# A change to a kernel

A Trainium2 kernel in raw Bass. Each change is traced through the code before it is run; then its result is given, and at the end why.

## The inputs

From the reference program:

~~~python
kernel_name = 'mk_cond_seq_d4_seqx_r4_5aba22'
~~~

The reference program's inputs, by name, type and shape:

~~~text
x: float32 [8, 256, 256]
cond_1024: float32 [8, 256]
L0_cond_W_ada: float32 [256, 1536]
L0_cond_b_ada: float32 [1536]
L0_cond_Wq: float32 [256, 256]
L0_cond_bq: float32 [256]
L0_cond_Wk: float32 [256, 256]
L0_cond_bk: float32 [256]
L0_cond_Wv: float32 [256, 256]
L0_cond_bv: float32 [256]
L0_cond_Wo: float32 [256, 256]
L0_cond_bo: float32 [256]
L0_cond_W1: float32 [256, 1024]
L0_cond_b1: float32 [1024]
L0_cond_W2: float32 [1024, 256]
L0_cond_b2: float32 [256]
L1_cond_Wqkv: float32 [256, 768]
L1_cond_Wproj: float32 [256, 256]
L1_cond_bproj: float32 [256]
L1_cond_W1: float32 [256, 1024]
L1_cond_b1: float32 [1024]
L1_cond_W2: float32 [1024, 256]
L1_cond_b2: float32 [256]
L1_cond_g1: float32 [256]
L1_cond_be1: float32 [256]
L1_cond_g2: float32 [256]
L1_cond_be2: float32 [256]
L1_cond_Wada: float32 [256, 1536]
L1_cond_bada: float32 [1536]
L2_cond_ln_g: float32 [256]
L2_cond_ln_b: float32 [256]
L2_cond_Wg: float32 [256, 256]
L2_cond_bg: float32 [256]
L2_cond_Wb: float32 [256, 256]
L2_cond_bb: float32 [256]
L2_cond_Wqkv: float32 [768, 256]
L2_cond_bqkv: float32 [768]
L2_cond_Wp: float32 [256, 256]
L2_cond_bp: float32 [256]
L2_cond_W1: float32 [1024, 256]
L2_cond_b1: float32 [1024]
L2_cond_W2: float32 [256, 1024]
L2_cond_b2: float32 [256]
L3_cond_Wqkv: float32 [256, 768]
L3_cond_bqkv: float32 [768]
L3_cond_Wproj: float32 [256, 256]
L3_cond_bproj: float32 [256]
L3_cond_W1: float32 [256, 1024]
L3_cond_b1: float32 [1024]
L3_cond_W2: float32 [1024, 256]
L3_cond_b2: float32 [256]
L3_cond_Wt: float32 [256, 1536]
L3_cond_bt: float32 [1536]
L3_cond_g1: float32 [256]
L3_cond_be1: float32 [256]
L3_cond_g2: float32 [256]
L3_cond_be2: float32 [256]
~~~

## The kernel

This version passes the check below. Parts that the changes do not touch are left out, as marked.

~~~python
from contextlib import ExitStack
import numpy as np
import concourse.bass as bass
from concourse import mybir
P = 128
B, N, D, H, FF = 8, 256, 256, 16, 1024
HD = D // H
T = N // P
KT = D // P
FT = FF // P
PAIRS = H // 2
GROUPS = 4
LAYERS = 4
STEPS = LAYERS * B
HAS_MLP = (True, True, False, True)
# ... lines 16 to 20 left out
KB = 3 * 2 * HD
# ... lines 22 to 45 left out
class Step:
    def __init__(self, off, reg=None):
        self.off, self.reg = off, reg
        self.layer, self.par = off // B, off % 2
    def back(self, n):
        return Step(self.off - n, self.reg)
    def ahead(self, n):
        return Step(self.off + n, self.reg)
    @property
    def exists(self):
        return self.reg is not None or 0 <= self.off < STEPS
    @property
# ... lines 58 to 63 stand in the diff
            return value
        assert value > 0
        return self.reg * per + value
    def count(self, per, c):
        return self._value(self.off, per, c)
    def mlp(self, per, c):
        return self._value(self.off - (B if self.layer > 2 else 0), per, c)
def cond_seq_blocks(nc, x, cond_t, vecs, rows, ada, weights, out):
    par_dram = nc.dram_tensor("par_dram", (LAYERS, B, NPAR, D), F32).ap()
    qk_dram = nc.dram_tensor("qk_dram", (2, 4, 2 * HD, PAIRS, N), F32).ap()
    with ExitStack() as ctx:
        def sb(name, shape, dt=F32):
            return ctx.enter_context(nc.sbuf_tensor(name, shape, dt))
        def sem(name):
            return ctx.enter_context(nc.semaphore(name))
        x_sb = sb("x_sb", [P, B, T, D])
        w_sb = [sb(f"w_sb{i}", [P, WCOLS]) for i in range(2)]
        ada_sb = sb("ada_sb", [P, KT, ADA])
        vec = sb("vec", [P, NVEC])
        cond_sb = sb("cond_sb", [P, KT, B])
# ... lines 84 to 93 stand in the diff
        v_aug = [sb(f"v_aug{i}", [P, T, H, 2 * HD]) for i in range(2)]
        xn1 = sb("xn1", [P, T, D])
        xn2 = sb("xn2", [P, T, D])
        ht1 = sb("ht1", [P, KT, N])
        ht2 = sb("ht2", [P, KT, N])
        q_hi, q_lo, k_hi, k_lo = (sb(n, [P, KT, N]) for n in ("q_hi", "q_lo", "k_hi", "k_lo"))
# ... lines 100 to 103 left out
        o_sb = [sb(f"o_sb{i}", [P, N]) for i in range(2)]
        rec = sb("rec", [P, T, 4])
        bv_scaled = sb("bv_scaled", [P, KT])
# ... lines 107 to 114 stand in the diff
        rstd = sb("rstd", [P, 2, T])
        eps_c = sb("eps_c", [P, T])
        half_c = sb("half_c", [P, T])
# ... lines 118 to 121 left out
        dense = [ctx.enter_context(nc.psum_tensor(f"dense{i}", [P, 512], F32)) for i in range(2)]
        s_bank = [ctx.enter_context(nc.psum_tensor(f"s_bank{i}", [P, 512], F32)) for i in range(2)]
        st_bank = [ctx.enter_context(nc.psum_tensor(f"st_bank{i}", [P, 512], F32)) for i in range(2)]
        o_bank = [ctx.enter_context(nc.psum_tensor(f"o_bank{i}", [P, 512], F32)) for i in range(2)]
        cond_ld, vec_ld, row_ld, ada_ld, w_ld = (sem(n) for n in ("cond_ld", "vec_ld", "row_ld", "ada_ld", "w_ld"))
        w_ld = [w_ld, sem("w_ld1"), sem("w_ld2"), sem("w_ld3")]
        x_ld = [sem(f"x_ld{i}") for i in range(3)]
        consts, cleared, stacks_filled = sem("consts"), sem("cleared"), sem("stacks_filled")
        silu_exp, silu_chain, silu_done = sem("silu_exp"), sem("silu_chain"), sem("silu_done")
        mod_ps, mod_chain, mod_done, par_st = sem("mod_ps"), sem("mod_chain"), sem("mod_done"), sem("par_st")
        par_ld = sem("par_ld")
        ln1_stats, ln1_mv, ln1_veps, ln1_rstd, xn1_done = (
            sem(n) for n in ("ln1_stats", "ln1_mv", "ln1_veps", "ln1_rstd", "xn1_done"))
        ln2_stats, ln2_mv, ln2_veps, ln2_rstd, xn2_done = (
            sem(n) for n in ("ln2_stats", "ln2_mv", "ln2_veps", "ln2_rstd", "xn2_done"))
        ht1_ps, ht1_sb, q_ps, k_ps, v_ps = (sem(n) for n in ("ht1_ps", "ht1_sb", "q_ps", "k_ps", "v_ps"))
        q_hi_sb, q_lo_sb, k_hi_sb, k_lo_sb, v_sb = (
            sem(n) for n in ("q_hi_sb", "q_lo_sb", "k_hi_sb", "k_lo_sb", "v_sb"))
        qk_spill, stack_ld = sem("qk_spill"), sem("stack_ld")
        s_ps, s_max, max_hi, max_lo, max_ps, max_sb, max_ld = (
            sem(n) for n in ("s_ps", "s_max", "max_hi", "max_lo", "max_ps", "max_sb", "max_ld"))
        st_ps, p_sb, o_ps, o_copy, ot_ps, rec_sb, ao_sb = (
# ... lines 144 to 149 stand in the diff
        def col(l, name, i):
            c = VECS[l, name][0] + i
            return vec[:, c:c + 1]
        def w_qkv(l, kt, c0, c1):
            return w_sb[l % 2][:, O_QKV + kt * 3 * D + c0:O_QKV + kt * 3 * D + c1]
        def w_o(l, kt):
            return w_sb[l % 2][:, O_O + kt * D:O_O + (kt + 1) * D]
        def w_1(l, kt, j):
            return w_sb[l % 2][:, O_1 + kt * FF + j * P:O_1 + kt * FF + (j + 1) * P]
        def w_2(l, j):
            return w_sb[l % 2][:, O_2 + j * D:O_2 + (j + 1) * D]
        def wait(eng, s, value):
            if not isinstance(value, int) or value > 0:
                eng.wait_ge(s, value)
        def run_steps(eng, step, boundary):
            for l in range(LAYERS):
                step(Step(l * B))
                boundary(l)
                first = 1 if 0 < l < LAYERS - 1 else 3
# ... lines 169 to 175 left out
        def split3(ap):
            return ap.rearrange("p (a n) -> p a n", a=2)
        block = ctx.enter_context(nc.Block())
        @block.sync
        def _(sp):
            sp.dma_start(cond_sb[:], cond_t).then_inc(cond_ld, 16)
            sp.dma_start(vec[:], vecs).then_inc(vec_ld, 16)
            sp.dma_start(x_sb[:, 0], x[0].rearrange("(t p) d -> p t d", p=P)).then_inc(x_ld[0], 16)
            sp.dma_start(ada_sb[:], ada[0]).then_inc(ada_ld, 16)
            sp.dma_start(row_in[:], rows[0].partition_broadcast(B)).then_inc(row_ld, 16)
            sp.dma_start(w_sb[0][:], weights[0]).then_inc(w_ld[0], 16)
            sp.dma_start(x_sb[:, 1], x[1].rearrange("(t p) d -> p t d", p=P)).then_inc(x_ld[1], 16)
            for t in range(T):
                sp.dma_start(x_sb[:, 2:B, t], x[2:B].rearrange("b (t p) d -> t p b d", p=P)[t]).then_inc(x_ld[2], 16)
            def store_rows(l):
                sp.wait_ge(mod_done, l + 1)
                sp.dma_start(par_dram[l], row_out[:]).then_inc(par_st, 16)
            def next_modulation(l):
                if l < LAYERS:
                    sp.wait_ge(mod_done, l)
                    n = 1 if l == 2 else 3
                    sp.dma_start(ada_sb[:, :, 0:n * 2 * D], ada[l]).then_inc(ada_ld, 16)
                    sp.dma_start(row_in[:], rows[l].partition_broadcast(B)).then_inc(row_ld, 16)
            def spill_and_stack(a):
                for part, tile, ready in ((0, q_hi, q_hi_sb), (1, q_lo, q_lo_sb), (2, k_hi, k_hi_sb), (3, k_lo, k_lo_sb)):
                    wait(sp, ready, a.count(1, 1))
                    dst = qk_dram[a.par, part].rearrange("r (t j) n -> j r t n", j=4)
                    sp.dma_start(dst, tile[:]).then_inc(qk_spill, 16)
                wait(sp, qk_spill, a.count(64, 64))
                for quad, part in enumerate((0, 0, 1)):
                    for e in range(2):
                        r0 = quad * 2 * HD + e * HD
                        src = qk_dram[a.par, part, e * HD:(e + 1) * HD]
# ... lines 209 to 213 left out
            def max_rows(g, half):
                wait(sp, max_sb, g.count(2, half + 1))
                h0 = half * H // 2
                for part in range(2):
                    dst = q_stack[g.par][KB + part:KB + part + 1, h0:h0 + H // 2, :]
                    src = max_t[half][part * H // 2:(part + 1) * H // 2, :]
                    sp.dma_start(dst, src).then_inc(max_ld, 16)
            def step(g):
                a, done = g.ahead(1), g.back(2)
                max_rows(g, 0)
                sp.wait_ge(par_st, 16 * (g.layer + 1))
                src = par_dram[g.layer].rearrange("b r d -> b (r d)")[bass.ds(g.seq, 1) if g.reg is not None else slice(g.seq, g.seq + 1)]
                sp.dma_start(par_sb[g.par][:].rearrange("p r d -> p (r d)"),
                             src.rearrange("b n -> (b n)").partition_broadcast(P)).then_inc(par_ld, 16)
# ... lines 228 to 232 left out
            def store(c):
                b = c.seq
                if c.reg is None:
                    sp.dma_start(out[b].rearrange("(t p) d -> p t d", p=P), x_sb[:, b]).then_inc(out_st, 16)
                else:
                    dst = out[bass.ds(b, 1)].rearrange("b (t p) d -> p (b t) d", p=P)
                    sp.dma_start(dst, x_sb[:, bass.ds(b, 1)].rearrange("p b t d -> p (b t) d")).then_inc(out_st, 16)
            def boundary(l):
                if l + 1 < LAYERS:
                    wait(sp, x2_done, Step(l * B - 1).count(1, 1))
                    wait(sp, proj_ps, Step(l * B - 1).count(1, 1))
                    sp.wait_ge(mod_done, l + 1)
# ... lines 245 to 253 left out
            for i in (Step(STEPS - 2), Step(STEPS - 1)):
                sp.wait_ge(x2_done, i.count(1, 1))
                store(i)
            sp.wait_ge(out_st, 16 * B)
        @block.gpsimd
        def _(pool):
# ... lines 260 to 273 left out
            pool.wait_ge(consts, 2)
            def power(i, which, mv_s, veps_s, rstd_s):
                wait(pool, mv_s, i.count(1, 1))
# ... lines 277 to 315 stand in the diff
                        for t in range(KT):
                            ins = nc.scalar.activation(dst[:, t].bitcast(F32R), src[:, t], ACT.Identity,
                                                       bias=col(l, which, t))
# ... lines 319 to 335 stand in the diff
                        ins = nc.scalar.activation(dst, src[:, t], ACT.Identity)
                    elif l == 2:
                        ins = nc.scalar.activation(dst, src[:, t], ACT.Identity, scale=D ** -0.5, bias=bv_scaled[:, t:t + 1])
                    else:
                        ins = nc.scalar.activation(dst, src[:, t], ACT.Identity, bias=col(l, "bv", t))
                ins.then_inc(aot_sb, 1)
            def gelus(c):
                l = c.layer
# ... lines 344 to 350 stand in the diff
            def exps(g):
                l = g.layer
                for p in range(PAIRS):
                    if p % 2 == 0:
                        wait(act, o_ps, g.count(4, p // 2 - 1) if p >= 4 else g.count(4, p // 2 + 3 - 4))
                    for kt in range(T):
                        wait(act, st_ps, g.count(16, 2 * p + kt + 1))
                        q0 = P if CAUSAL[l] and kt else 0
                        src = split3(st_bank[kt][:])[:, :, q0:N]
                        nc.scalar.activation(probs[p % 4][:, kt, :, q0:N], src, ACT.Exp,
# ... lines 361 to 380 stand in the diff
            for s in range(2):
                nc.vector.memset(q_stack[s][:], 0.0).then_inc(stacks_filled, 1)
                nc.vector.memset(k_stack[s][:], 1.0).then_inc(stacks_filled, 1)
                nc.vector.memset(v_aug[s][:], 1.0).then_inc(stacks_filled, 1)
            dve.wait_ge(silu_exp, 1)
            nc.vector.tensor_scalar(silu_t[:], silu_t[:], 1.0, None, ALU.add).then_inc(silu_chain, 1)
# ... lines 387 to 389 left out
            nc.vector.tensor_tensor(silu_sb[:], cond_sb[:], silu_t[:], ALU.mult).then_inc(silu_done, 1)
# ... lines 391 to 395 left out
            def modulation(l):
# ... lines 397 to 410 left out
                else:
                    for ln in range(2):
                        for t in range(KT):
                            i = 4 * ln + t
                            v0 = 6 * ln + t
                            shift, scale = cols[:, i], cols[:, i + KT]
                            fac, add = mod[:, l, ln, 0, t], mod[:, l, ln, 1, t]
# ... lines 418 to 427 left out
                if l == 2:
# ... lines 429 to 434 left out
                    nc.vector.tensor_tensor(row_out[:, 3], row_t[:, 0], row_t[:, 1], ALU.add).then_inc(mod_done, 1)
                else:
                    link(nc.vector.tensor_tensor(row_out[:, 0], r[:, 0], row_in[:, 0], ALU.add))
                    link(nc.vector.tensor_tensor(row_out[:, 2], r[:, 1], row_in[:, 2], ALU.add))
                    nc.vector.tensor_tensor(row_out[:, 1], row_out[:, 0], row_in[:, 1], ALU.mult)
# ... lines 440 to 446 stand in the diff
                ins.then_inc(s, 1)
            def norm_mv(which, s):
                for t in range(T):
                    ins = nc.vector.bn_aggr(mv[:, which, t], stats[:, which, t])
                ins.then_inc(s, 1)
            def normalize(i, which, rstd_s, dst, s):
                wait(dve, rstd_s, i.count(1, 1))
                for t in range(T):
                    ins = nc.vector.tensor_scalar(dst[:, t], x_of(i)[:, t], mv[:, which, t, 0:1], rstd[:, which, t:t + 1],
                                                  ALU.subtract, ALU.mult)
                ins.then_inc(s, 1)
# ... lines 458 to 464 stand in the diff
                wait(dve, ht1_ps, i.count(1, 0))
                normalize(i, 0, ln1_rstd, xn1, xn1_done)
            def score_max(g, j):
                p, qt = j // 2, j % 2
                wait(dve, s_ps, g.count(16, j + 1))
                bank = s_bank[(j + (j >= 8)) % 2]
                k1 = P if CAUSAL[g.layer] and qt == 0 else N
                nc.vector.tensor_reduce(neg_max[:, qt, 2 * p:2 * p + 2], split3(bank[:])[:, :, 0:k1], AX.X, ALU.max,
                                        negate=True).then_inc(s_max, 1)
            def max_split(g, half):
                h0 = half * H // 2
                hi = max_parts[:, half, :, 0]
                lo = max_parts[:, half, :, 1]
                src = neg_max[:, :, h0:h0 + H // 2]
                wait(dve, max_ps, g.count(2, half + 1 - 2))
                wait(dve, s_max, g.count(16, 8 * half + 8))
                nc.vector.tensor_copy(hi.bitcast(F32R), src).then_inc(max_hi, 1)
                wait(dve, max_hi, g.count(2, half + 1))
                nc.vector.tensor_tensor(lo.bitcast(F32R), src, hi, ALU.subtract).then_inc(max_lo, 1)
            def max_copy(g, half):
# ... lines 485 to 501 stand in the diff
                wait(dve, ready, a.count(1, 1))
                src = split3(dense[bank][:])
                if QKV_BIAS[l]:
                    for t in range(KT):
                        ins = nc.vector.scalar_tensor_tensor(dst[:, t].bitcast(F32R), src[:, t], col(l, which, t), hi[:, t],
                                                             ALU.add, ALU.subtract)
                else:
                    ins = nc.vector.tensor_tensor(dst[:].bitcast(F32R), src, hi[:], ALU.subtract)
                ins.then_inc(s, 1)
            def times_gate(c, src, row, s):
# ... lines 512 to 538 stand in the diff
                nc.vector.tensor_copy(o_sb[q % 2][:], o_bank[q % 2][:, 0:N]).then_inc(o_copy, 1)
            def out_norm(g, q):
                wait(dve, ot_ps, g.count(4, q + 1))
                o4 = o_bank[q % 2][:, N:2 * N].rearrange("p (t h d) -> p t h d", t=T, h=4)
                wait(dve, ao_sb, g.count(4, q))
                nc.vector.reciprocal(rec[:], o4[:, :, :, HD]).then_inc(rec_sb, 1)
                wait(dve, rec_sb, g.count(4, q + 1))
                if q == 0:
                    wait(dve, aot_ps, g.count(1, 0))
                dst = ao[:, :, 4 * HD * q:4 * HD * (q + 1)].rearrange("p t (h d) -> p t h d", h=4)
# ... lines 549 to 625 stand in the diff
            last = Step(STEPS - 1)
            first_residual(last)
            wait(dve, x1_done, last.count(1, 1))
            norm_stats(last, 1, ln2_stats)
# ... lines 630 to 636 stand in the diff
            mm, tr = nc.tensor.matmul, nc.tensor.transpose
            def modulation(l):
                pe.wait_ge(ada_ld, 16 * (l + 1))
                pe.wait_ge(cond_ld, 16)
                pe.wait_ge(silu_done, 1)
                cs = silu_sb if l in (1, 3) else cond_sb
                chunks = [k * 2 + t for k in ((0, 1) if l == 2 else (0, 1, 3, 4)) for t in range(KT)]
                for i, ch in enumerate(chunks):
                    for kt in range(KT):
                        ins = mm(dense[1][:, i * B:(i + 1) * B], ada_cols(l, kt, ch * P, (ch + 1) * P), cs[:, kt],
                                 start=kt == 0, stop=kt == KT - 1)
                ins.then_inc(mod_ps, 1)
                for i, ch in enumerate((0, 1) if l == 2 else (2, 5)):
                    for kt in range(KT):
                        ins = mm(dense[0][0:B, i * D:(i + 1) * D], cs[:, kt], ada_cols(l, kt, ch * D, (ch + 1) * D),
                                 start=kt == 0, stop=kt == KT - 1)
                ins.then_inc(mod_ps, 1)
            def ada_cols(l, kt, c0, c1):
                return ada_sb[:, kt, c0:c1]
            def transposed(bank, src, ready):
                for t in range(T):
                    for kt in range(KT):
                        ins = tr(bank[:, kt * N + t * P:kt * N + (t + 1) * P], src[:, t, kt * P:(kt + 1) * P], ident[:])
# ... lines 660 to 673 stand in the diff
                    for kt in range(KT):
                        c0 = which * D + t * P
                        ins = mm(dense[bank][:, t * N:(t + 1) * N], w_qkv(a.layer, kt, c0, c0 + P), ht1[:, kt],
                                 start=kt == 0, stop=kt == KT - 1)
# ... lines 678 to 730 stand in the diff
                    pos = j + (j >= 8)
                    if j == 0:
# ... lines 733 to 742 left out
                    bank = s_bank[pos % 2]
# ... lines 744 to 752 left out
            def max_turn(g, half):
                wait(pe, max_lo, g.count(2, half + 1))
                wait(pe, s_max, g.count(16, 7 if half == 0 else 16))
                for qt in range(T):
                    ins = tr(s_bank[half % 2][0:H, qt * P:(qt + 1) * P],
                             max_parts[:, half, qt].rearrange("p a h -> p (a h)"), ident[:])
                ins.then_inc(max_ps, 1)
            def score_t(g, *pairs):
                for p in pairs:
# ... lines 762 to 765 left out
                    for kt in range(T):
# ... lines 767 to 769 left out
                        bank = split3(st_bank[kt][:])
                        ins = mm(bank[:, :, q0:N], k_stack[g.par][0:KM, p, kt * P:(kt + 1) * P].bitcast(F32R),
                                 q_stack[g.par][0:KM, 2 * p:2 * p + 2, q0:N].bitcast(F32R), start=True, stop=not causal)
                        if causal:
                            ins = mm(bank[:, :, kt * P:(kt + 1) * P], ident_b[:], mask_k[:], start=False, stop=True)
# ... lines 775 to 781 stand in the diff
                    for j in range(4):
                        pr = probs[(2 * q + j // 2) % 4]
                        ins = mm(o_bank[q % 2][32 * j:32 * j + 32, q0:N], v_aug[g.par][:, kt, 4 * q + j, :],
                                 pr[:, kt, j % 2, q0:N], start=kt == 0, stop=kt == T - 1)
                ins.then_inc(o_ps, 1)
            def out_turn(g, q):
                wait(pe, o_copy, g.count(4, q + 1))
                for t in range(T):
                    ins = tr(o_bank[q % 2][:, N + t * P:N + (t + 1) * P], o_sb[q % 2][:, t * P:(t + 1) * P], ident[:])
                ins.then_inc(ot_ps, 1)
# ... lines 792 to 850 stand in the diff
                    pe.wait_ge(v_sb, l * B + 2)
                    pe.wait_ge(k_lo_sb, l * B + 2)
                    if l and HAS_MLP[l - 1]:
                        pe.wait_ge(gelu_sb, Step(l * B - 1).mlp(4, 4))
                    modulation(l + 1)
                    pe.wait_ge(mod_done, l + 2)
            pe.wait_ge(consts, 6)
            modulation(0)
            pe.wait_ge(mod_done, 1)
            first = Step(0)
# ... lines 861 to 876 stand in the diff
        return w.reshape(-1, P, w.shape[1]).transpose(1, 0, 2)
    def L(l, name):
# ... lines 879 to 925 left out
~~~

## The check

Each version is built for the chip and then run in the instruction-level simulator with its race detector on. The run must end, and the outputs must be finite and agree with the reference within bounds. A version can fail by a data race, a semaphore race, a deadlock, NaN or inf, wrong values, a read of memory that it has not written, or a refusal by the build. The simulator fills memory that was never written with NaN and refuses most reads of bytes that still belong to an earlier tile. The race detector takes semaphore waits and drains, with what follows from them, as order. Queue order serves between TensorE's matmuls and transposes, except in the row-tile case below; on another engine it does not order a compute instruction's write after an earlier compute instruction's read, whatever the distance. It also counts as data races, when nothing orders them, two engines on one PSUM bank and 32-partition quadrant, reads included; two matmuls from different row tiles of one tiling mode into one bank and quadrant; and two Pool instructions in which different Q7 cores both read or both write the same 16 partitions, the cores being counted from each operand's start partition. A wait on an engine's compute instruction covers its earlier compute instructions. Most reads of SBUF or PSUM bytes last written under another tensor's name are refused, padding included.

## Change 1, to the kernel above

~~~diff
--- before.py
+++ after.py
@@ -58,6 +58,9 @@
     def seq(self):
         b = self.off % B
         return b if self.reg is None else self.reg + b
+    @property
+    def wrapped_seq(self):
+        return self.seq if self.reg is None else (self.reg + self.off % B) % B
     def _value(self, first, per, c):
         value = first * per + c
         if self.reg is None:
@@ -84,10 +87,10 @@
         silu_sb = sb("silu_sb", [P, KT, B])
         silu_t = sb("silu_t", [P, KT, B])
         mod = sb("mod", [P, LAYERS, 2, 2, KT, B])
+        mod_now = sb("mod_now", [P, 2, 2, KT, 1])
         mod_t = sb("mod_t", [P, KT, B])
         row_in = sb("row_in", [B, NROW, D])
         row_out = sb("row_out", [B, NPAR, D])
-        row_t = sb("row_t", [B, 2, D])
         par_sb = [sb(f"par_sb{i}", [P, NPAR, D]) for i in range(2)]
         q_stack = [sb(f"q_stack{i}", [P, H, N]) for i in range(2)]
         k_stack = [sb(f"k_stack{i}", [P, PAIRS, N]) for i in range(2)]
@@ -107,8 +110,9 @@
         ao = sb("ao", [P, T, D])
         ao_t = sb("ao_t", [P, KT, N])
         hid = sb("hid", [P, FT, N])
-        xg = sb("xg", [P, T, D])
+        xg = [sb(f"xg{i}", [P, T, D]) for i in range(2)]
         prod = sb("prod", [P, T, D])
+        row_t = prod[0:B]
         stats = sb("stats", [P, 2, T, 6])
         mv = sb("mv", [P, 2, T, 2])
         veps = sb("veps", [P, 2, T])
@@ -144,6 +148,7 @@
             sem(n) for n in ("st_ps", "p_sb", "o_ps", "o_copy", "ot_ps", "rec_sb", "ao_sb"))
         aot_ps, aot_sb, proj_ps, prod1, xg1, x1_done = (
             sem(n) for n in ("aot_ps", "aot_sb", "proj_ps", "prod1", "xg1", "x1_done"))
+        mod1_now, mod2_now = sem("mod1_now"), sem("mod2_now")
         ht2_ps, ht2_sb, w1_ps, gelu_sb, w2_ps, prod2, xg2, x2_done = (
             sem(n) for n in ("ht2_ps", "ht2_sb", "w1_ps", "gelu_sb", "w2_ps", "prod2", "xg2", "x2_done"))
         out_st = sem("out_st")
@@ -277,39 +282,46 @@
                 nc.gpsimd.tensor_tensor(veps[:, which, :], mv[:, which, :, 1], eps_c[:], ALU.add).then_inc(veps_s, 1)
                 wait(pool, veps_s, i.count(1, 1))
                 nc.gpsimd.tensor_tensor(rstd[:, which, :], veps[:, which, :], half_c[:], ALU.pow).then_inc(rstd_s, 1)
-            def addend(c, row, s):
+            def addend(c, which, s):
                 sl = x_sb[:, bass.ds(c.seq, 1)] if c.reg is not None else x_sb[:, c.seq:c.seq + 1]
-                for t in range(T):
-                    ins = nc.gpsimd.tensor_tensor(xg[:, t:t + 1, :], sl[:, 0, t:t + 1], par_sb[c.par][:, row:row + 1, :], ALU.add)
-                ins.then_inc(s, 1)
+                row = 2 * which + 1
+                nc.gpsimd.tensor_tensor(xg[which][:], sl[:, 0], par_sb[c.par][:, row:row + 1, :].to_broadcast([P, T, D]),
+                                        ALU.add).then_inc(s, 1)
+            def pick(i, norm, s):
+                m = mod[:, i.layer, norm]
+                src = m[:, :, :, bass.ds(i.seq, 1)] if i.reg is not None else m[:, :, :, i.seq:i.seq + 1]
+                nc.gpsimd.tensor_copy(mod_now[:, norm], src).then_inc(s, 1)
             def step(g):
-                c, a = g.back(1), g.ahead(1)
+                c, a, n = g.back(1), g.ahead(1), g.ahead(2)
+                if a.exists:
+                    pool.wait_ge(mod_done, a.layer + 1)
+                    pick(a, 0, mod1_now)
                 if c.exists:
-                    wait(pool, x2_done, c.count(1, 0))
-                    wait(pool, par_ld, c.count(16, 16))
-                if a.exists:
-                    power(a, 0, ln1_mv, ln1_veps, ln1_rstd)
-                if c.exists:
-                    addends(c)
-            def addends(c):
-                addend(c, 1, xg1)
-                power(c, 1, ln2_mv, ln2_veps, ln2_rstd)
-                addend(c, 3, xg2)
+                    power(c, 1, ln2_mv, ln2_veps, ln2_rstd)
+                    if c.layer != 2:
+                        pick(c, 1, mod2_now)
+                    addend(c, 1, xg2)
+                wait(pool, par_ld, g.count(16, 16))
+                if n.exists:
+                    power(n, 0, ln1_mv, ln1_veps, ln1_rstd)
+                addend(g, 0, xg1)
             power(Step(0), 0, ln1_mv, ln1_veps, ln1_rstd)
+            pool.wait_ge(mod_done, 1)
+            pick(Step(0), 0, mod1_now)
+            power(Step(1), 0, ln1_mv, ln1_veps, ln1_rstd)
             run_steps(pool, step, lambda l: None)
-            step_last = Step(STEPS - 1)
-            wait(pool, x2_done, step_last.count(1, 0))
-            wait(pool, par_ld, step_last.count(16, 16))
-            addends(step_last)
+            last = Step(STEPS - 1)
+            power(last, 1, ln2_mv, ln2_veps, ln2_rstd)
+            pick(last, 1, mod2_now)
+            addend(last, 1, xg2)
         @block.scalar
         def _(act):
             act.wait_ge(cond_ld, 16)
             nc.scalar.activation(silu_t[:], cond_sb[:], ACT.Exp, scale=-1.0).then_inc(silu_exp, 1)
             def hi_parts(a):
                 l = a.layer
-                for which, ps, bank, dst, done, spilled in (
-                        ("bq", q_ps, 0, q_hi, q_hi_sb, qk_spill), ("bk", k_ps, 1, k_hi, k_hi_sb, qk_spill)):
-                    wait(act, spilled, a.count(64, 0))
+                for which, ps, bank, dst, done in (("bq", q_ps, 0, q_hi, q_hi_sb), ("bk", k_ps, 1, k_hi, k_hi_sb)):
+                    wait(act, qk_spill, a.count(64, 0))
                     wait(act, ps, a.count(1, 1))
                     src = split3(dense[bank][:])
                     if QKV_BIAS[l]:
@@ -319,17 +331,33 @@
                     else:
                         ins = nc.scalar.activation(dst[:].bitcast(F32R), src, ACT.Identity)
                     ins.then_inc(done, 1)
+            def value_copy(a):
                 wait(act, v_ps, a.count(1, 1))
                 wait(act, o_ps, a.count(4, 4 - 2 * 4))
                 if a.off < 2:
                     act.wait_ge(stacks_filled, 6)
                 src = dense[0][:].rearrange("p (t h d) -> p t h d", t=T, h=H)
                 nc.scalar.activation(v_aug[a.par][:, :, :, 0:HD], src, ACT.Copy).then_inc(v_sb, 1)
+            def modulate(i, norm, bank, ready, v, dst, done):
+                wait(act, ready, v)
+                src = split3(bank[:])
+                m = mod_now[:, norm]
+                for t in range(KT):
+                    ins = nc.scalar.activation(dst[:, t], src[:, t], ACT.Identity, scale=m[:, 0, t], bias=m[:, 1, t])
+                ins.then_inc(done, 1)
+            def modulate1(a):
+                wait(act, v_ps, a.count(1, 0))
+                wait(act, mod1_now, a.count(1, 1))
+                modulate(a, 0, o_bank[1], ht1_ps, a.count(1, 1), ht1, ht1_sb)
+            def modulate2(c):
+                wait(act, w1_ps, c.mlp(4, 0))
+                wait(act, mod2_now, c.mlp(1, 1))
+                modulate(c, 1, o_bank[1], ht2_ps, c.mlp(1, 1), ht2, ht2_sb)
             def ao_transposed(c):
                 l = c.layer
                 wait(act, aot_ps, c.count(1, 1))
                 wait(act, proj_ps, c.count(1, 0))
-                src = split3(dense[1][:])
+                src = split3(o_bank[0][:])
                 for t in range(KT):
                     dst = ao_t[:, t]
                     if l == 1:
@@ -344,7 +372,7 @@
                 wait(act, w2_ps, c.mlp(1, 0))
                 for i in range(FT // 2):
                     wait(act, w1_ps, c.mlp(4, i + 1))
-                    src = split3(dense[i % 2][:])
+                    src = split3(dense[(i + 1) % 2][:])
                     for k in range(2):
                         ins = nc.scalar.activation(hid[:, 2 * i + k], src[:, k], ACT.Gelu, bias=col(l, "b1", 2 * i + k))
                     ins.then_inc(gelu_sb, 1)
@@ -361,20 +389,28 @@
                                              scale=SCORE_SCALE[l]).then_inc(p_sb, 1)
             def step(g):
                 c, a = g.back(1), g.ahead(1)
-                if c.exists:
-                    ao_transposed(c)
-                if a.exists:
+                mlp = c.exists and HAS_MLP[c.layer]
+                if a.exists:
+                    modulate1(a)
                     hi_parts(a)
-                if c.exists and HAS_MLP[c.layer]:
+                if mlp:
+                    modulate2(c)
+                if a.exists:
+                    value_copy(a)
+                if mlp:
                     gelus(c)
                 exps(g)
+                ao_transposed(g)
             act.wait_ge(vec_ld, 16)
             nc.scalar.activation(bv_scaled[:], vec[:, VECS[2, "bv"][0]:VECS[2, "bv"][0] + KT], ACT.Copy,
                                  scale=D ** -0.5).then_inc(silu_exp, 1)
             act.wait_ge(silu_exp, 2)
-            hi_parts(Step(0))
+            first = Step(0)
+            modulate1(first)
+            hi_parts(first)
+            value_copy(first)
             run_steps(act, step, lambda l: None)
-            ao_transposed(Step(STEPS - 1))
+            modulate2(Step(STEPS - 1))
             gelus(Step(STEPS - 1))
         @block.vector
         def _(dve):
@@ -440,7 +476,7 @@
                     nc.vector.tensor_tensor(row_out[:, 3], row_out[:, 2], row_in[:, 3], ALU.mult).then_inc(mod_done, 1)
                 dve.wait_ge(mod_done, l + 1)
             def x_of(i):
-                return x_sb[:, bass.ds(i.seq, 1)][:, 0] if i.reg is not None else x_sb[:, i.seq]
+                return x_sb[:, bass.ds(i.wrapped_seq, 1)][:, 0] if i.reg is not None else x_sb[:, i.seq]
             def norm_stats(i, which, s):
                 for t in range(T):
                     ins = nc.vector.bn_stats(stats[:, which, t], x_of(i)[:, t])
@@ -458,7 +494,7 @@
             def ln1_a(i):
                 if i.layer == 0:
                     for q in range(3):
-                        if i.reg is not None or q <= min(i.off, 2):
+                        if q <= min(i.off, 2):
                             dve.wait_ge(x_ld[q], 32 if q == 2 else 16)
                 norm_stats(i, 0, ln1_stats)
             def ln1_c(i):
@@ -485,17 +521,6 @@
                 wait(dve, max_ps, g.count(2, half + 1))
                 wait(dve, max_ld, g.count(64, 32 * half + 32 - 64))
                 nc.vector.tensor_copy(max_t[half][:], s_bank[half % 2][0:H, 0:N]).then_inc(max_sb, 1)
-            def modulate(i, ln, bank, ps, dst, s, v):
-                wait(dve, ps, v)
-                src = split3(dense[bank][:])
-                for t in range(KT):
-                    m = mod[:, i.layer, ln]
-                    if i.reg is None:
-                        fac, add = m[:, 0, t, i.seq:i.seq + 1], m[:, 1, t, i.seq:i.seq + 1]
-                    else:
-                        fac, add = m[:, 0, t, bass.ds(i.seq, 1)], m[:, 1, t, bass.ds(i.seq, 1)]
-                    ins = nc.vector.tensor_scalar(dst[:, t], src[:, t], fac, add, ALU.mult, ALU.add)
-                ins.then_inc(s, 1)
             def lo_part(a, which, bank, ready, hi, dst, s):
                 l = a.layer
                 wait(dve, qk_spill, a.count(64, 0))
@@ -512,27 +537,27 @@
                 for t in range(T):
                     ins = nc.vector.tensor_tensor(prod[:, t], src[:, t], par_sb[c.par][:, row], ALU.mult)
                 ins.then_inc(s, 1)
-            def residual(c, src, s_xg, s):
-                wait(dve, s_xg, c.count(1, 1))
-                nc.vector.tensor_tensor(x_of(c), src, xg[:], ALU.add).then_inc(s, 1)
+            def residual(c, src, which, ready, s):
+                wait(dve, ready, c.count(1, 1))
+                nc.vector.tensor_tensor(x_of(c), src, xg[which][:], ALU.add).then_inc(s, 1)
             def first_residual(c):
                 wait(dve, proj_ps, c.count(1, 1))
                 wait(dve, par_ld, c.count(16, 16))
                 if c.layer == 2:
-                    residual(c, split3(dense[1][:]), xg1, x1_done)
+                    residual(c, split3(o_bank[0][:]), 0, xg1, x1_done)
                 else:
-                    times_gate(c, split3(dense[1][:]), 0, prod1)
+                    times_gate(c, split3(o_bank[0][:]), 0, prod1)
                     wait(dve, prod1, c.mlp(1, 1))
-                    residual(c, prod[:], xg1, x1_done)
+                    residual(c, prod[:], 0, xg1, x1_done)
             def second_residual(c):
                 if c.layer == 2:
                     wait(dve, xn2_done, c.count(1, 1))
                     times_gate(c, xn2, 2, prod2)
                 else:
                     wait(dve, w2_ps, c.mlp(1, 1))
-                    times_gate(c, split3(dense[0][:]), 2, prod2)
+                    times_gate(c, split3(dense[1][:]), 2, prod2)
                 wait(dve, prod2, c.count(1, 1))
-                residual(c, prod[:], xg2, x2_done)
+                residual(c, prod[:], 1, xg2, x2_done)
             def out_copy(g, q):
                 wait(dve, o_ps, g.count(4, q + 1))
                 wait(dve, ot_ps, g.count(4, q + 1 - 2))
@@ -549,77 +574,67 @@
                 nc.vector.tensor_tensor(dst, o4[:, :, :, 0:HD],
                                         rec[:].unsqueeze(3).to_broadcast([P, T, 4, HD]), ALU.mult).then_inc(ao_sb, 1)
             def step(g):
-                c, a = g.back(1), g.ahead(1)
+                c, a, n = g.back(1), g.ahead(1), g.ahead(2)
                 mlp = c.exists and HAS_MLP[c.layer]
-                if a.exists and a.layer > 0:
-                    wait(dve, x2_done, a.count(1, 1 - B))
                 score_max(g, 0)
-                if a.exists:
-                    ln1_a(a)
-                    wait(dve, ln1_stats, a.count(1, 1))
                 score_max(g, 1)
-                if a.exists:
-                    norm_mv(0, ln1_mv)
                 score_max(g, 2)
-                if a.exists:
-                    ln1_c(a)
-                score_max(g, 3)
                 if c.exists:
                     first_residual(c)
                     wait(dve, x1_done, c.count(1, 1))
-                score_max(g, 4)
-                if a.exists:
-                    wait(dve, v_ps, a.count(1, 0))
-                    modulate(a, 0, 0, ht1_ps, ht1, ht1_sb, a.count(1, 1))
+                score_max(g, 3)
                 if c.exists:
                     norm_stats(c, 1, ln2_stats)
                     wait(dve, ln2_stats, c.count(1, 1))
-                score_max(g, 5)
+                score_max(g, 4)
                 if c.exists:
                     norm_mv(1, ln2_mv)
-                score_max(g, 6)
-                score_max(g, 7)
-                max_split(g, 0)
+                if a.exists:
+                    lo_part(a, "bq", 0, q_hi_sb, q_hi, q_lo, q_lo_sb)
                 if c.exists:
                     if mlp:
                         wait(dve, ht2_ps, c.mlp(1, 0))
                     normalize(c, 1, ln2_rstd, xn2, xn2_done)
-                score_max(g, 8)
+                score_max(g, 5)
+                if a.exists:
+                    lo_part(a, "bk", 1, k_hi_sb, k_hi, k_lo, k_lo_sb)
+                score_max(g, 6)
+                score_max(g, 7)
+                max_split(g, 0)
                 max_copy(g, 0)
-                if a.exists:
-                    lo_part(a, "bq", 0, q_hi_sb, q_hi, q_lo, q_lo_sb)
-                score_max(g, 9)
-                if a.exists:
-                    lo_part(a, "bk", 1, k_hi_sb, k_hi, k_lo, k_lo_sb)
-                score_max(g, 10)
-                score_max(g, 11)
-                if mlp:
-                    wait(dve, w1_ps, c.mlp(4, 0))
-                    modulate(c, 1, 1, ht2_ps, ht2, ht2_sb, c.mlp(1, 1))
-                for j in range(12, 16):
+                for j in range(8, 16):
                     score_max(g, j)
                 max_split(g, 1)
                 max_copy(g, 1)
                 out_copy(g, 0)
-                if c.exists:
-                    second_residual(c)
+                if n.exists:
+                    ln1_a(n)
+                    wait(dve, ln1_stats, n.count(1, 1))
+                out_copy(g, 1)
+                if n.exists:
+                    norm_mv(0, ln1_mv)
                 out_norm(g, 0)
-                out_copy(g, 1)
+                if n.exists:
+                    ln1_c(n)
                 out_norm(g, 1)
                 out_copy(g, 2)
                 out_norm(g, 2)
                 out_copy(g, 3)
                 out_norm(g, 3)
+                if c.exists:
+                    second_residual(c)
             def boundary(l):
                 if l + 1 < LAYERS:
                     modulation(l + 1)
             first = Step(0)
-            ln1_a(first)
-            dve.wait_ge(ln1_stats, 1)
-            norm_mv(0, ln1_mv)
-            ln1_c(first)
-            modulation(0)
-            modulate(first, 0, 0, ht1_ps, ht1, ht1_sb, 1)
+            for i in (first, Step(1)):
+                if i.off == 1:
+                    modulation(0)
+                    dve.wait_ge(ht1_ps, 1)
+                ln1_a(i)
+                dve.wait_ge(ln1_stats, i.off + 1)
+                norm_mv(0, ln1_mv)
+                ln1_c(i)
             lo_part(first, "bq", 0, q_hi_sb, q_hi, q_lo, q_lo_sb)
             lo_part(first, "bk", 1, k_hi_sb, k_hi, k_lo, k_lo_sb)
             run_steps(dve, step, boundary)
@@ -630,7 +645,6 @@
             dve.wait_ge(ln2_stats, last.count(1, 1))
             norm_mv(1, ln2_mv)
             normalize(last, 1, ln2_rstd, xn2, xn2_done)
-            modulate(last, 1, 1, ht2_ps, ht2, ht2_sb, last.mlp(1, 1))
             second_residual(last)
         @block.tensor
         def _(pe):
@@ -660,14 +674,12 @@
                 ins.then_inc(ready, 1)
             def ht1_t(a):
                 wait(pe, xn1_done, a.count(1, 1))
-                c = a.back(2)
-                wait(pe, v_sb, a.count(1, 0))
-                if c.off > 0 or c.reg is not None:
-                    wait(pe, prod2, c.count(1, 0))
-                transposed(dense[0], xn1, ht1_ps)
+                wait(pe, ao_sb, a.count(4, 4 - 2 * 4))
+                transposed(o_bank[1], xn1, ht1_ps)
             def q_product(a):
                 pe.wait_ge(w_ld[a.layer], 16)
                 wait(pe, ht1_sb, a.count(1, 1))
+                wait(pe, v_sb, a.count(1, 0))
                 qk_product(a, 0, 0, q_ps)
             def qk_product(a, which, bank, ready):
                 for t in range(KT):
@@ -678,53 +690,61 @@
                 ins.then_inc(ready, 1)
             def k_product(a):
                 c = a.back(2)
-                if c.exists and c.off >= 0:
-                    wait(pe, x1_done, c.count(1, 1))
+                wait(pe, k_lo_sb, a.count(1, 0))
+                if c.off > 0 or c.reg is not None:
+                    wait(pe, prod2, c.count(1, 0))
                 qk_product(a, 1, 1, k_ps)
-            def v_product(a):
-                wait(pe, q_lo_sb, a.count(1, 1))
-                for t in range(T):
-                    for kt in range(KT):
-                        ins = mm(dense[0][:, t * D:(t + 1) * D], ht1[:, kt, t * P:(t + 1) * P],
-                                 w_qkv(a.layer, kt, 2 * D, 3 * D), start=kt == 0, stop=kt == KT - 1)
-                ins.then_inc(v_ps, 1)
-            def ao_t_t(c):
-                wait(pe, ao_sb, c.count(4, 4))
-                wait(pe, k_lo_sb, c.count(1, 2) if c.off + 1 < STEPS else c.count(1, 1))
-                transposed(dense[1], ao, aot_ps)
-            def projection(c):
-                wait(pe, aot_sb, c.count(1, 1))
-                for t in range(T):
-                    for kt in range(KT):
-                        ins = mm(dense[1][:, t * D:(t + 1) * D], ao_t[:, kt, t * P:(t + 1) * P], w_o(c.layer, kt),
-                                 start=kt == 0, stop=kt == KT - 1)
-                ins.then_inc(proj_ps, 1)
+            def v_product(a, t):
+                if t == 0:
+                    wait(pe, q_lo_sb, a.count(1, 1))
+                for kt in range(KT):
+                    ins = mm(dense[0][:, t * D:(t + 1) * D], ht1[:, kt, t * P:(t + 1) * P],
+                             w_qkv(a.layer, kt, 2 * D, 3 * D), start=kt == 0, stop=kt == KT - 1)
+                if t == T - 1:
+                    ins.then_inc(v_ps, 1)
+            def ao_turn(g):
+                wait(pe, ao_sb, g.count(4, 4))
+                transposed(o_bank[0], ao, aot_ps)
+            def projection(c, t):
+                if t == 0:
+                    wait(pe, aot_sb, c.count(1, 1))
+                for kt in range(KT):
+                    ins = mm(o_bank[0][:, t * D:(t + 1) * D], ao_t[:, kt, t * P:(t + 1) * P], w_o(c.layer, kt),
+                             start=kt == 0, stop=kt == KT - 1)
+                if t == T - 1:
+                    ins.then_inc(proj_ps, 1)
             def ht2_t(c, a):
                 wait(pe, xn2_done, c.count(1, 1))
                 if a is not None and a.exists:
-                    wait(pe, k_lo_sb, a.count(1, 1))
-                wait(pe, x1_done, c.count(1, 1))
-                transposed(dense[1], xn2, ht2_ps)
-            def mlp_up(c, a, i):
-                if i == 0:
-                    wait(pe, ht2_sb, c.mlp(1, 1))
-                    if a is not None and a.exists:
-                        wait(pe, v_sb, a.count(1, 1))
-                elif i >= 2:
-                    wait(pe, gelu_sb, c.mlp(4, i - 1))
-                for k in range(2):
-                    for kt in range(KT):
-                        ins = mm(dense[i % 2][:, k * N:(k + 1) * N], w_1(c.layer, kt, 2 * i + k), ht2[:, kt],
-                                 start=kt == 0, stop=kt == KT - 1)
-                ins.then_inc(w1_ps, 1)
-            def mlp_down(c, t):
-                if t == 0:
-                    wait(pe, gelu_sb, c.mlp(4, 4))
-                for j in range(FT):
-                    ins = mm(dense[0][:, t * D:(t + 1) * D], hid[:, j, t * P:(t + 1) * P], w_2(c.layer, j),
+                    wait(pe, ht1_sb, a.count(1, 1))
+                transposed(o_bank[1], xn2, ht2_ps)
+            def mlp_up(c, a, i, k):
+                if k == 0:
+                    if i == 0:
+                        wait(pe, ht2_sb, c.mlp(1, 1))
+                        if a is not None and a.exists:
+                            wait(pe, k_lo_sb, a.count(1, 1))
+                    elif i == 1:
+                        if a is not None and a.exists:
+                            wait(pe, v_sb, a.count(1, 1))
+                    else:
+                        wait(pe, gelu_sb, c.mlp(4, i - 1))
+                for kt in range(KT):
+                    ins = mm(dense[(i + 1) % 2][:, k * N:(k + 1) * N], w_1(c.layer, kt, 2 * i + k), ht2[:, kt],
+                             start=kt == 0, stop=kt == KT - 1)
+                if k == 1:
+                    ins.then_inc(w1_ps, 1)
+            def mlp_down(c, lo, hi):
+                for i in range(lo, hi):
+                    t, j = i // FT, i % FT
+                    if i == 0:
+                        wait(pe, gelu_sb, c.mlp(4, 3))
+                    if i == 6:
+                        wait(pe, gelu_sb, c.mlp(4, 4))
+                    ins = mm(dense[1][:, t * D:(t + 1) * D], hid[:, j, t * P:(t + 1) * P], w_2(c.layer, j),
                              start=j == 0, stop=j == FT - 1)
-                if t == T - 1:
-                    ins.then_inc(w2_ps, 1)
+                    if i == T * FT - 1:
+                        ins.then_inc(w2_ps, 1)
             def score(g, *tiles):
                 for j in tiles:
                     p, qt = j // 2, j % 2
@@ -775,7 +795,15 @@
                         ins.then_inc(st_ps, 1)
             def values(g, q):
                 wait(pe, v_sb, g.count(1, 1))
-                wait(pe, ao_sb, g.count(4, q - 1))
+                if q == 0 and g.off > 0:
+                    wait(pe, x1_done, g.count(1, 0))
+                elif q == 1:
+                    if g.ahead(1).exists:
+                        wait(pe, ht1_sb, g.count(1, 2))
+                    if g.off > 0 and HAS_MLP[g.back(1).layer]:
+                        wait(pe, ht2_sb, g.back(1).mlp(1, 1))
+                elif q > 1:
+                    wait(pe, ao_sb, g.count(4, q - 1))
                 wait(pe, p_sb, g.count(16, 4 * q + 4))
                 for kt in range(T):
                     q0 = P if CAUSAL[g.layer] and kt else 0
@@ -792,59 +820,78 @@
             def step(g):
                 c, a = g.back(1), g.ahead(1)
                 mlp = c.exists and HAS_MLP[c.layer]
+                def up(i, k):
+                    if mlp:
+                        mlp_up(c, a, i, k)
+                def down(lo, hi):
+                    if mlp:
+                        mlp_down(c, lo, hi)
+                if a.exists:
+                    ht1_t(a)
+                score(g, 0, 1)
                 if c.exists:
-                    ao_t_t(c)
-                score(g, 0, 1, 2)
+                    projection(c, 0)
+                score(g, 2)
                 if c.exists:
-                    projection(c)
+                    projection(c, 1)
+                if a.exists:
+                    q_product(a)
                 score(g, 3)
                 if a.exists:
-                    ht1_t(a)
-                score(g, 4, 5, 6)
-                if a.exists:
-                    q_product(a)
-                score(g, 7)
-                if a.exists:
                     k_product(a)
-                max_turn(g, 0)
-                score(g, 8, 9)
-                if a.exists:
-                    v_product(a)
-                score(g, 10, 11)
+                score(g, 4, 5)
+                if a.exists:
+                    v_product(a, 0)
                 if mlp:
                     ht2_t(c, a)
+                if a.exists:
+                    v_product(a, 1)
+                score(g, 6, 7)
+                up(0, 0)
+                score(g, 8)
+                max_turn(g, 0)
+                up(0, 1)
+                score(g, 9)
+                up(1, 0)
+                score(g, 10)
+                up(1, 1)
+                score(g, 11)
+                up(2, 0)
                 score(g, 12)
-                if mlp:
-                    mlp_up(c, a, 0)
+                up(2, 1)
                 score(g, 13)
-                if mlp:
-                    mlp_up(c, a, 1)
-                score(g, 14, 15)
-                if mlp:
-                    mlp_up(c, a, 2)
+                up(3, 0)
+                score(g, 14)
+                up(3, 1)
                 score_t(g, 0)
-                if mlp:
-                    mlp_up(c, a, 3)
+                score(g, 15)
+                down(0, 4)
                 max_turn(g, 1)
+                down(4, 5)
                 score_t(g, 1)
-                if mlp:
-                    mlp_down(c, 0)
+                down(5, 7)
                 score_t(g, 2)
                 values(g, 0)
-                if mlp:
-                    mlp_down(c, 1)
                 score_t(g, 3)
+                down(7, 8)
                 out_turn(g, 0)
                 score_t(g, 4)
                 values(g, 1)
                 score_t(g, 5)
+                down(8, 9)
                 out_turn(g, 1)
                 score_t(g, 6)
                 values(g, 2)
                 score_t(g, 7)
+                down(9, 10)
                 out_turn(g, 2)
+                down(10, 11)
                 values(g, 3)
+                down(11, 12)
                 out_turn(g, 3)
+                down(12, 14)
+                ao_turn(g)
+                down(14, 16)
             def boundary(l):
                 if l + 1 < LAYERS:
                     wait(pe, prod2, Step(l * B - 1).count(1, 1))
@@ -861,16 +908,17 @@
             ht1_t(first)
             q_product(first)
             k_product(first)
-            v_product(first)
+            for t in range(T):
+                v_product(first, t)
             run_steps(pe, step, boundary)
             last = Step(STEPS - 1)
-            ao_t_t(last)
-            projection(last)
+            for t in range(T):
+                projection(last, t)
             ht2_t(last, None)
             for i in range(FT // 2):
-                mlp_up(last, None, i)
-            for t in range(T):
-                mlp_down(last, t)
+                for k in range(2):
+                    mlp_up(last, None, i, k)
+            mlp_down(last, 0, T * FT)
 def _pack(inputs):
     g = {k: np.asarray(v) for k, v in inputs.items()}
     def tiles(w):
~~~

### Trace

1. Hunks in order.
 - `wrapped_seq`: index modulo B for register steps.
 - Buffers: new `mod_now` [P,2,2,KT,1]; `xg` becomes two tiles; `row_t` becomes `prod[0:B]`.
 - Semaphores: new `mod1_now`, `mod2_now`.
 - Pool: `addend` takes one broadcast add; new `pick` copies a column of `mod` into `mod_now`; the `x2_done` waits go; LN1 power runs two steps ahead.
 - ACT: `modulate1`/`modulate2` move here and read `o_bank[1]`; `ao_transposed` reads `o_bank[0]` at the end of its step; `gelus` swaps dense banks.
 - DVE: `modulate` goes, LN1 is done for `g.ahead(2)`, `second_residual` moves to the step's end.
 - PE: ht1/ht2 transposes go to `o_bank[1]`, ao transpose and projection to `o_bank[0]`, `mlp_down` to `dense[1]`; products are split and reordered; `values` gets new waits.

2. dense banks. `mlp_up` i=0..3 uses banks 1,0,1,0.
 - i=0 waits `k_lo_sb` of a (bank 1 free of K), i=1 waits `v_sb` of a, i=2 waits gelu 1, i=3 waits gelu 2.
 - `mlp_down` writes bank 1 after `gelu_sb` 3, the read of i=2; at i=6 it waits gelu 4 before hid 6 and 7.
 - The next `k_product` waits `prod2` c.count(1,0) with c = a.back(2), so the previous DVE read of `dense[1]` is over. `q_product` waits `v_sb`, and gelu 4 was already awaited. These close.

3. o_bank[0]. `ao_turn(g)` waits `ao_sb` 4g+4. `projection` waits `aot_sb`. `values(g,0)` waits `x1_done` g.count(1,0), which is step g-1's residual. For g=0 there is no earlier reader. The two projection halves are consecutive groups in one bank, so the second start clears only bits of a finished half. Closed.

4. o_bank[1]. `ht1_t(a)` waits `ao_sb` 4a-4 = 4g, the end of out_norm of step g-1. `ht2_t` waits `ht1_sb` of a. `values(g,1)` waits `ht1_sb` g+2 increments, index a, and `ht2_sb` for c. At g=31 a is absent, and `ao_turn(30)` already waited `ao_sb` 124. Closed.

5. ht1 on ACT: `modulate1(a)` waits `v_ps` a.count(1,0), so V of a-1 (and Q, K before it in the PE queue) has read `ht1`. ht2 waits `w1_ps` c.mlp(4,0). Closed.

6. x of n=g+2 in layer 1 or later was written in DVE step g-5; many DVE waits on later Pool or PE work (`ln1_rstd`, `s_ps`) cover it. Pool reads x in `addend(g,0)` after `power(c,1)` waited on `ln2_mv`, which covers all earlier DVE instructions. Closed.

7. xg. Pool writes `xg[0]` for g; the last reader is first_residual(c) in DVE step g, before `ln2_mv` of c, awaited by `power(c,1)`. `xg[1]` was last read at the end of DVE step g-1, also before `ln2_mv` of c. Closed, including g=31, where n is absent.

8. par_sb. The DMA for g follows `max_rows(g,0)`, which waits on DVE's max_copy of step g. `second_residual(g-2)` ends DVE step g-1, having waited `xg2`. Closed.

9. mv and xn1. `normalize(n)` waits `ht1_ps` n, so the transposes of a are done. `norm_mv(0)` for n overwrites mv read by normalize(a): DVE's `s_ps` waits of step g follow `ht1_t(a)`, which waited `xn1_done`. In the prologue, `dve.wait_ge(ht1_ps, 1)` does this job. Closed.

10. mod_now[:,1]. `pick(c,1)` follows `power(c,1)`; `modulate2(c-1)` was awaited by `values(g-1,1)` through `ht2_sb`, then by DVE through `o_ps`, then by Pool through `ln2_mv`. Closed.

11. mod_now[:,0] in a middle trip. There is one slot. Is `pick(a,0)` in Pool step g ordered after `modulate1(g)`, ACT's last read? Pool in step g-1 ran `power(n,0)`, a wait on `ln1_mv` of g+1. DVE issued that `norm_mv` after `out_copy(g-1,1)`, which waits `o_ps`; the matmul follows `wait(pe, ht1_sb, g.count(1, 2))` of `values(g-1,1)`, which covers `ht1_sb` of index g. Closed for g≥1.

12. The same question at g=0, where no previous step supplies that chain. Pool's program is:
 - `power(Step(0),...)`, `pool.wait_ge(mod_done, 1)`, `pick(Step(0), 0, mod1_now)`, then `power(Step(1),...)`.
 - Step 0 opens with `pool.wait_ge(mod_done, a.layer + 1)` (value 1, already met) and `pick(a, 0, mod1_now)` for Step(1), a write of `mod_now[:, 0]`.

 ACT's `modulate1(first)` reads `mod_now[:, 0]` as scale and bias after `mod1_now` 1 and `ht1_ps` 1, and signals `ht1_sb` 1.

13. Search for an edge from `ht1_sb` 1 to that Pool write. Pool's only later wait on another engine is `ln1_mv` 2. Before that increment DVE runs modulation(0), `dve.wait_ge(ht1_ps, 1)`, `ln1_a` (x_ld, ln1_stats 2) and `norm_mv`. `ht1_ps` comes from PE's transposes, which precede `modulate1(first)`; PE waits `ht1_sb` only in `q_product(first)`, later. DVE's `lo_part(first)`, which would carry ACT's progress, comes after `norm_mv(1)` and `ln1_c(1)`. `power(Step(1))` otherwise waits only on Pool's own `veps_s`. `mod_done` 1 precedes everything. No edge exists.

14. Could unprinted lines supply one? The omitted Pool lines precede `pool.wait_ge(consts, 2)`; the omitted modulation lines run before `ht1_ps` is awaited and before `modulate1(first)` can have `mod_done`-dependent data. `run_steps` visibly begins with `step(Step(l * B))`. So the gap stands in printed code.

15. Would it show as values? After `ht1_ps` 1, ACT has its two activations to do, while DVE does four instructions and Pool two before the second pick. In time ACT probably reads first, so the values likely stay right. The race detector goes by order, however, and an ACT read against a Pool write is two engines with no semaphore between them.

16. Other places. Phantom n=32, if the omitted loop lines take g=30 with a register, only normalizes sequence 0 into an unread `xn1`; `wrapped_seq` keeps it in bounds. `row_t` in `prod` is written in modulation, whose protection for the preceding residual read partly lies in omitted lines; left unjudged. For deadlock in step g: `power(c,1)` precedes Pool's `par_ld` wait, and `ht2_t`'s `xn2_done` needs scores up to 4 only, already issued. No cycle is seen.

17. Weighing: the prologue's unordered overwrite of `mod_now[:, 0]` (Pool pick for Step 1 against ACT's modulate1 for Step 0) is present on every schedule as a missing edge, and is met before the first full step. Nothing earlier is found. The forecast is a data race.

Verdict before the run: it fails with a data race (chance of passing: 10 in 100).

### Result

The version failed with a data race.

~~~text
RaceCondition: Single-core race (core 0)
WRITE(mod_now) without proper synchronization with prior op READ(mod_now) which is Activation instruction #3, but this WRITE is only synchronized with Activation instructions through #1.
Prior Instruction I-1375 : ACT Activation wait:S[ht1_ps]>=1 out=[dt.float32@ht1_set:[[512, 128], [1, 256]]] in=[dt.float32@o_bank1_set:[[512, 128], [1, 256]], dt.float32@mod_now_set+2:[[8, 128], [1, 1]], dt.float32@mod_now_set:[[8, 128], [1, 1]], 0] func=ActivationFunctionType.Identity 
Current Instruction I-843 :  PL TensorCopy wait:S[mod_done]>=1 out=[dt.float32@mod_now_set:[[8, 128], [1, 4]]] in=[dt.float32@mod_set+1:[[256, 128], [8, 4]]]  update:S[mod1_now]++1
~~~

## Why change 1 failed

Another version passed the same check. Against the failing version:

~~~diff
--- before.py
+++ after.py
@@ -294,6 +294,8 @@
             def step(g):
                 c, a, n = g.back(1), g.ahead(1), g.ahead(2)
                 if a.exists:
+                    if g.off == 0:
+                        pool.wait_ge(ht1_sb, 1)
                     pool.wait_ge(mod_done, a.layer + 1)
                     pick(a, 0, mod1_now)
                 if c.exists:
@@ -639,6 +641,7 @@
             lo_part(first, "bk", 1, k_hi_sb, k_hi, k_lo, k_lo_sb)
             run_steps(dve, step, boundary)
             last = Step(STEPS - 1)
+            dve.wait_ge(x2_done, last.count(1, 0))
             first_residual(last)
             wait(dve, x1_done, last.count(1, 1))
             norm_stats(last, 1, ln2_stats)
~~~

`mod_now` has one slot per norm. In the prologue Pool runs `pick(Step(0), 0, mod1_now)`, and ACT's `modulate1(first)` reads it as scale and bias. Step 0 of Pool then runs `pick(a, 0, mod1_now)` for Step(1), overwriting the slot. Its only new wait is `mod_done` 1, already met.

The only other wait on another engine between the two picks is `ln1_mv` 2. It carries DVE's `dve.wait_ge(ht1_ps, 1)`, hence PE's transposes, which come before ACT's read. So Pool knows ACT only through #1, the `silu_exp` activation that led to `mod_done`. The read is #3, after `bv_scaled`. I-843 reads `mod_set+1`, sequence 1, and I-1375 waits `ht1_ps` 1: the named pair.

Later steps are ordered by `wait(pe, ht1_sb, g.count(1, 2))` through `o_ps`, `norm_mv` and `ln1_mv`. At g=0 no earlier step supplies that. `pool.wait_ge(ht1_sb, 1)` under `g.off == 0` adds the missing edge after ACT's last read, a cure. The repair's other added line, `dve.wait_ge(x2_done, last.count(1, 0))`, only holds DVE's `first_residual(last)` behind the `second_residual` of the step before; it touches no access to `mod_now` and gives Pool's second pick no edge.

The deciding rule, from the check and the message, is that a cross-engine write after a read needs a semaphore chain. The Trainium skill's architecture page calls unsynced concurrent access a real hazard. On a chip an early pick would give sequence 0 the factors of sequence 1; that timing was not run.

The trace in hindsight. Steps 12 and 13 decided it: step 12 set out the two consecutive picks, and step 13 searched for an edge from `ht1_sb` 1 to the second write and found none. The message agrees in writer, reader and missing edge.

Step 11's count holds: for the step before g, `g.count(1, 2)` is g+1, which covers index g. That chain starts only after step 0.

Step 14 held that left-out lines supply no edge, and the message bears that out. Step 16's remarks on the omitted loop lines and on `row_t` rest on left-out lines; the result settles neither. Step 15's view that values probably stay right was not run.

To carry over. When a change moves per-step parameters into a single-slot buffer refilled by another engine, check the first refill after the prologue separately, because the reuse order that the loop gets from the preceding step does not exist there.
